# A change to a kernel

A Trainium2 kernel in raw Bass. Each change is traced through the code before it is run; then its result is given, and at the end why.

## The inputs

The reference program's inputs, by name, type and shape:

~~~text
r_item_emb_d128: float32 [2048, 128]
r_item_id: int32 [2048]
r_likes_level: int32 [2048]
r_views_level: int32 [2048]
r_item_seq: int32 [2048, 50]
L0_rec_item_table: float32 [91718, 128]
L0_rec_cate_table: float32 [11, 128]
L0_rec_mm_w: float32 [128, 128]
L0_rec_mm_b: float32 [128]
L0_rec_mm_ln_g: float32 [128]
L0_rec_mm_ln_b: float32 [128]
L0_rec_aw1: float32 [512, 64]
L0_rec_ab1: float32 [64]
L0_rec_aw2: float32 [64, 1]
L0_rec_ab2: float32 [1]
L0_rec_se_w1: float32 [5, 2]
L0_rec_se_b1: float32 [2]
L0_rec_se_w2: float32 [2, 5]
L0_rec_se_b2: float32 [5]
L0_rec_bil_W: float32 [4, 128, 128]
L0_rec_cross_K: float32 [2, 1920, 1920]
L0_rec_cross_bias: float32 [2, 1920]
L0_rec_w1: float32 [1920, 512]
L0_rec_b1: float32 [512]
L0_rec_ln1g: float32 [512]
L0_rec_ln1b: float32 [512]
L0_rec_w2: float32 [512, 256]
L0_rec_b2: float32 [256]
L0_rec_ln2g: float32 [256]
L0_rec_ln2b: float32 [256]
L0_rec_w3: float32 [256, 1]
L0_rec_b3: float32 [1]
~~~

## The kernel

This version passes the check below. Parts that the changes do not touch are left out, as marked.

~~~python
from contextlib import ExitStack
import concourse.bass as bass
from concourse import mybir
ALU = mybir.AluOpType
ACT = mybir.ActivationFunctionType
AX = mybir.AxisListType
F32 = mybir.dt.float32
F32R = mybir.dt.float32r
I32 = mybir.dt.int32
P = 128
EMB = 128
SEQ = 50
HID = 64
FIELDS = 5
FEATS = FIELDS + FIELDS * (FIELDS - 1) // 2
TILES = (4, 4, 4, 4)
# ... lines 17 to 20 left out
GRP = 10
SUB = 5
NG = SEQ // GRP
# ... lines 24 to 30 left out
SBUFS = 3
BANKS = 3
# ... lines 33 to 35 left out
DMA = 16
# ... lines 37 to 47 left out
for _name, _n in (("g1", 4), ("lb1", 4), ("g2", 2), ("lb2", 2), ("w3", 2 * TPC * TPC), ("cb", 2 * FEATS), ("ab1t", 1), ("aw2h", 2)):
# ... lines 49 to 51 left out
BLOCKS = 2 * FEATS * UNITS
STREAM = BLOCKS + FEATS
STEPS = 2 * FEATS
EARLY = 2
EXTRA = FEATS * UNITS
LEAD = 3
OPEN_TILES = 3
OPEN_STEPS = LEAD + NG * OPEN_TILES
EARLY_AT = OPEN_STEPS
# ... lines 61 to 69 stand in the diff
class Step:
# ... lines 71 to 81 stand in the diff
    plan[-1].last = True
    for k in range(FEATS):
        plan.append(Step(0, k, (0, EARLY), k * UNITS))
        plan[-1].early = True
    for c in range(CHUNKS):
# ... lines 87 to 92 stand in the diff
    where = group_steps()
# ... lines 94 to 112 stand in the diff
def link(eng, sem, ins):
    ins.then_inc(sem, 1)
    eng.wait_ge(sem, 1).then_inc(sem, -1)
def build(nc, idx_d, table_d, cate_d, embT_d, rows_d, cols_d, mmw_d, aw1_d, bil_d, kx_d, w1_d, w2_d, out_d, ntiles):
    assert sum(TILES) == ntiles
    with ExitStack() as ctx:
# ... lines 119 to 122 left out
        def sem(name):
            return ctx.enter_context(nc.semaphore(name))
        dnn_d = nc.dram_tensor("dnn_scratch", (ntiles, P, FEATS, P), F32, kind="Internal").ap()
        img_d = nc.dram_tensor("img_scratch", (ntiles, P, EMB), F32, kind="Internal").ap()
        xps = ps("xps", [P, BANKS + 1, 512])
        FCB = BANKS
# ... lines 129 to 135 stand in the diff
        spare = xps[:, 0:2, :].rearrange("p k n -> p (k n)")
        tps2 = spare[:, 0:SUB * P]
        gps2 = spare[:, SUB * P:(SUB + 1) * P]
        hscore2 = xps[:, 2, 0:GRP]
        x_at = -(-nc.sbuf_base // 32) * 32
        x1f = sb("x1f", [P, TPC, FEATS, P])
        x0f = sb("x0f", [P, TPC, FEATS, P])
        assert nc.sbuf_base == x_at + 8 * TPC * FEATS * P
        X1l = nc.alloc_sbuf_tensor_at("X1l", [P, TPC, FEATS, P], F32R, offset=x_at)
        X0l = nc.alloc_sbuf_tensor_at("X0l", [P, TPC, FEATS, P], F32R, offset=x_at + 4 * TPC * FEATS * P)
        X0h = sb("X0h", [P, TPC, FEATS, P], F32R)
        X1h = sb("X1h", [P, TPC, FEATS, P], F32R)
# ... lines 148 to 153 left out
        eT = sb("eT", [P, 2, SUB * P])
# ... lines 155 to 158 left out
        tT = sb("tT", [P, 2, P])
# ... lines 160 to 169 left out
        cb = tiny[:, 0:2]
# ... lines 171 to 183 left out
        tgt = sb("tgt", [P, EMB])
# ... lines 185 to 199 left out
        ident = sb("ident", [P, P])
# ... lines 201 to 216 left out
        def col(name, k, n=1):
            a, _ = COLS[name]
            return cols[:, a + k:a + k + n]
# ... lines 220 to 232 left out
        img_landed = [sem(f"img_landed{i}") for i in range(SBUFS)]
        act_done = sem("act_done")
# ... lines 235 to 242 left out
        x_ready = sem("x_ready")
        x0_free = sem("x0_free")
        bank_free = sem("bank_free")
# ... lines 246 to 250 left out
        feat_landed = [sem(f"feat_landed{i}") for i in range(SBUFS)]
        e_landed = [sem(f"e_landed{i}") for i in range(NG)]
        S_free = sem("S_free")
        tp_ready = sem("tp_ready")
        tp_free = sem("tp_free")
        tp2_ready = sem("tp2_ready")
        tp2_free = sem("tp2_free")
        eT_ready = sem("eT_ready")
        eT_free = sem("eT_free")
# ... lines 260 to 263 left out
        weighed = sem("weighed")
        e_free = sem("e_free")
        sum_done = sem("sum_done")
# ... lines 267 to 272 stand in the diff
        m_ready = sem("m_ready")
        fvar_ready = sem("fvar_ready")
        fsd_ready = sem("fsd_ready")
        tgt_ready = sem("tgt_ready")
        tT_ready = sem("tT_ready")
# ... lines 278 to 292 left out
        plan = make_plan()
        opening, early = plan[:EARLY_AT], plan[EARLY_AT:CHUNK_AT]
# ... lines 295 to 306 left out
        def by_tile(x, tiles):
            return x.rearrange("p (t b) -> p t b", b=P)[:, tiles[0]:tiles[1], :]
        def some(x, p):
            return x[:, p.tiles[0]:p.tiles[1], p.n, :]
        def fresh(p):
            return some((x1f, x0f)[p.layer], p)
        def e_sub(g, u, s):
            return e[:, g * GRP + 2 * s + u, :]
        block = ctx.enter_context(nc.Block())
        @block.sync
        def _(sp):
            sp.dma_start(idx_all[:], idx_d).then_inc(idx_in, DMA)
            sp.dma_start(dn[:].rearrange("p f b -> p (f b)"), embT_d).then_inc(img_in, DMA)
            sp.dma_start(mmw, mmw_d).then_inc(img_in, DMA)
            sp.dma_start(img_rows.rearrange("p q n -> p (q n)"), rows_d[:, 0:IMG_ROWS]).then_inc(img_in, DMA)
            sp.dma_start(rows[:], rows_d[:, IMG_ROWS:NROWS]).then_inc(consts_in, DMA)
            sp.dma_start(cols[:], cols_d).then_inc(consts_in, DMA)
            sp.dma_start(aw1, aw1_d.rearrange("(q p) n -> p q n", p=P)).then_inc(consts_in, DMA)
            sp.dma_start(bil[:], bil_d.rearrange("i d e -> d i e")).then_inc(late_in, DMA)
            sp.dma_start(w2[:], w2_d.rearrange("(k p) n -> p k n", p=P)).then_inc(late_in, DMA)
            for w in range(TOTAL):
# ... lines 328 to 331 left out
                sp.dma_start(raw[:, raw_slot(w), 0:width(w)], src).then_inc(raw_landed[raw_slot(w)], DMA)
            sp.wait_ge(out_stored, CHUNKS * DMA)
        @block.gpsimd
        def _(pool):
            nc.gpsimd.memset(ident[:], 0.0).then_inc(ident_z, 1)
# ... lines 337 to 339 left out
            pool.wait_ge(idx_in, DMA)
            def gather(dst, table, t, s, landed):
# ... lines 342 to 344 left out
                ).then_inc(landed, DMA)
# ... lines 346 to 352 left out
            for t in range(ntiles):
                for g in range(NG):
# ... lines 355 to 358 left out
                    for s in range(g * GRP, (g + 1) * GRP):
                        gather(e[:, s, :], table_d, t, s, e_landed[g])
                        if (s + 1) % (GRP if t < OPEN_TILES else SUB) == 0:
                            pool.wait_ge(e_landed[g], (t * GRP + s + 1 - g * GRP) * DMA)
        @block.tensor
        def _(pe):
            mm = nc.tensor.matmul
            def images():
                pe.wait_ge(img_in, 3 * DMA)
# ... lines 368 to 379 stand in the diff
                for s in range(SUB):
                    last = nc.tensor.transpose(tps2[:, s * P:(s + 1) * P], e_sub(g, 1, s), ident[:])
                if swing:
# ... lines 383 to 388 stand in the diff
                nc.tensor.transpose(gps, tgt[:], ident[:]).then_inc(tp_ready, 1)
            def hidden(shared=True):
                pe.wait_ge(te_ready, 1).then_inc(te_ready, -1)
                for a, b in ((0, 512), (512, SUB * P)):
                    if a and shared:
                        pe.wait_ge(hscore_free, 1).then_inc(hscore_free, -1)
                    for u in range(2):
                        last = mm(hsum[u * HID:(u + 1) * HID, a:b], A12[:], eT[:, u, a:b], start=True, stop=False)
                    if b == SUB * P:
                        last.then_inc(eT_free, 2)
                    for u in range(2):
                        last = mm(hsum[u * HID:(u + 1) * HID, a:b], A3[:], teT[:, u, a:b], start=False, stop=True)
                last.then_inc(h_ready, 1)
            def score(to=hscore):
                pe.wait_ge(hid_ready, 1).then_inc(hid_ready, -1)
                for s in range(SUB):
                    last = mm(to[:, 2 * s:2 * s + 2], hidT[:, s * P:(s + 1) * P], col("aw2h", 0, 2), start=True, stop=True)
                last.then_inc(score_ready, 1)
            def head_share(t):
                par = t % 2
                pe.wait_ge(tT_ready, 1).then_inc(tT_ready, -1)
                pe.wait_ge(bank4_free, 1).then_inc(bank4_free, -1)
                mm(mps[:, P:2 * P], A02[:], tT[:, par, :], start=True, stop=True)
                mm(mps[:, 2 * P:2 * P + 1], tT[:, par, :], avec[:], start=True, stop=True).then_inc(m_ready, 1)
# ... lines 413 to 418 left out
            def tail_turn(t):
                pe.wait_ge(se_ready, 1).then_inc(se_ready, -1)
                pe.wait_ge(tp_free, 1).then_inc(tp_free, -1)
                for f in range(FIELDS):
                    last = nc.tensor.transpose(tps[:, f * P:(f + 1) * P], S[:, t % SBUFS, f, :], ident[:])
                last.then_inc(tp_ready, 1)
            def tail_bilinear():
                pe.wait_ge(seT_ready, 1).then_inc(seT_ready, -1)
                pe.wait_ge(bank4_free, 1).then_inc(bank4_free, -1)
                for i in range(4):
                    last = mm(mps[:, i * P:(i + 1) * P], bil[:, i, :], dn[:, i, :], start=True, stop=True)
                last.then_inc(m_ready, 1)
# ... lines 431 to 438 stand in the diff
                pe.wait_ge(w_ready, 1).then_inc(w_ready, -1)
                for i in range(KG):
                    k = kg * KG + i
                    if p.n == 0:
                        pe.wait_ge(x_ready, 1).then_inc(x_ready, -1)
# ... lines 444 to 446 left out
                    m2 = mm(out, wl, Xh[:, a:b, k, :], start=False, stop=(k == FEATS - 1))
                    if i == 0:
                        m0.then_inc(split_free, 1)
                        if p.chunk and p.k == 0 and kg == 0:
# ... lines 451 to 455 left out
            def w1_products(c):
                T = TILES[c]
                assert T > 1
                tiles = [b for b in (0, 1, 3, 2) if b < T]
                whole = FEATS - LOOK if c == CHUNKS - 1 else FEATS
                order = [(k, b) for k in range(whole) for b in tiles] + [(k, b) for b in range(T) for k in range(whole, FEATS)]
                for k, b in order:
                    if b == 0:
                        pe.wait_ge(w_ready, 1).then_inc(w_ready, -1)
                        pe.wait_ge(x_ready, 1).then_inc(x_ready, -1)
                    if k == 0 and b < BANKS:
                        pe.wait_ge(bank_free, 1).then_inc(bank_free, -1)
# ... lines 468 to 486 left out
                for b in range(T, BANKS):
                    pe.wait_ge(bank_free, 1).then_inc(bank_free, -1)
# ... lines 489 to 511 left out
            def fc_w3(T):
                pe.wait_ge(bank4_free, 1).then_inc(bank4_free, -1)
                for js in pairs(T):
                    pe.wait_ge(g_ready, 1).then_inc(g_ready, -1)
                    for j in js:
                        for k in range(H2 // P):
                            last = mm(mps[0:T, 0:P], col("w3", (k * TPC + j) * TPC, T), g2T([j], k)[:, 0, :],
                                      start=(j == 0 and k == 0), stop=(j == T - 1 and k == H2 // P - 1))
                last.then_inc(logits_ready, 1)
            def opening_step(p):
                if p.summed:
                    pe.wait_ge(hscore_free, 1).then_inc(hscore_free, -1)
                    score(hscore2)
                if p.open:
                    hidden(shared=p.last)
                if p.pair is not None:
                    tail_bilinear()
                if p.lift is not None:
# ... lines 530 to 542 stand in the diff
                T, k = p.fc, p.k
                products(p, 0)
                if T and 2 <= k < T + 2:
                    fc_turn1(k - 2)
                if p.open:
                    hidden()
                if p.pair is not None:
                    tail_bilinear()
                if p.grp:
# ... lines 552 to 558 stand in the diff
                    fc_turn2(pairs(T)[0])
                if T > 2 and k == T + 4:
                    fc_turn2(pairs(T)[1])
                if T and k == T + 5:
                    fc_w3(T)
                products(p, 2)
                if T and 2 <= k < T + 2:
# ... lines 566 to 572 stand in the diff
            images()
            pe.wait_ge(ident_ok, 1)
            pe.wait_ge(consts_ok, 1)
            for p in opening:
                if p.lift == 0:
# ... lines 578 to 587 stand in the diff
                if j < T:
                    fc_turn1(j, j)
                if j:
                    fc_w2(j - 1, j - 1)
            for q, js in enumerate(pairs(T)):
# ... lines 593 to 595 left out
        def _(act):
            af = nc.scalar.activation
            def done(ins):
                link(act, act_done, ins)
            def images():
                act.wait_ge(img_var, 1).then_inc(img_var, -1)
                af(img_sd, img_mv[:, :, 1], ACT.Sqrt, bias=eps[:]).then_inc(img_sd_ready, 1)
                act.wait_ge(img_norm, 1).then_inc(img_norm, -1)
                flat = dn[:].rearrange("p t n -> p (t n)")
                af(flat, flat, ACT.Gelu).then_inc(img_gelu, 1)
                act.wait_ge(img_gelu, 1).then_inc(img_gelu, -1)
                act.dma_start(img_d.rearrange("t p n -> p t n"), dn[:]).then_inc(img_stored, DMA)
                act.wait_ge(img_stored, DMA)
# ... lines 609 to 620 stand in the diff
                if swing is not None:
                    af(tT[:, swing % 2, :], gps2, ACT.Copy).then_inc(tT_ready, 1)
                done(af(eT[:, 1, :], tps2, ACT.Copy))
                act.sem_inc(tp2_free, 1)
                act.sem_inc(eT_ready, 1)
            def copy_tT(t):
                act.wait_ge(tp_ready, 1).then_inc(tp_ready, -1)
                done(af(tT[:, t % 2, :], gps, ACT.Copy))
                act.sem_inc(tp_free, 1)
                act.sem_inc(tT_ready, 1)
            def exps(g):
                act.wait_ge(sc_ready, 1).then_inc(sc_ready, -1)
                if g:
                    af(corr[:, g:g + 1], nmax[:, g - 1:g], ACT.Exp, scale=-1.0, bias=nmax[:, g:g + 1])
                done(af(pw[:], sc[:, g, :], ACT.Exp, bias=nmax[:, g:g + 1], accum_out=gsum[:, g:g + 1]))
                act.sem_inc(p_ready, 1)
            def weigh(g):
                for s in range(GRP):
                    x = e[:, g * GRP + s, :]
                    last = af(x, x, ACT.Copy, scale=pw[:, s:s + 1])
                last.then_inc(weighed, 1)
            def tail_gate():
                act.wait_ge(gate_ready, 1).then_inc(gate_ready, -1)
                af(g5[:], g5[:], ACT.Exp, scale=-1.0).then_inc(gexp_ready, 1)
            def tail_copy(t, opened=False):
                if 0 < t <= TILES[0]:
                    act.wait_ge(dn_free, 1).then_inc(dn_free, -1)
                elif t:
                    act.wait_ge(dnn_stored, DMA * (t - TILES[0]))
# ... lines 650 to 653 left out
                else:
                    act.wait_ge(tp_ready, 1).then_inc(tp_ready, -1)
                    done(af(dn[:, 0:FIELDS, :].rearrange("p s b -> p (s b)"), tps, ACT.Copy))
                    act.sem_inc(tp_free, 1)
                act.sem_inc(S_free, 1)
                act.sem_inc(seT_ready, 1)
            def tail_store(t):
                act.wait_ge(dn_full, 1).then_inc(dn_full, -1)
                act.dma_start(dnn_d[t], dn[:, 0:FEATS, :]).then_inc(dnn_stored, DMA)
            def tail_hi(j):
                act.wait_ge(dn_full, 1).then_inc(dn_full, -1)
                af(X0h[:, j, :, :], dn[:, 0:FEATS, :], ACT.Copy).then_inc(hi_done, 1)
            def w_hi(w):
                rs, n = raw_slot(w), width(w)
                act.wait_ge(raw_landed[rs], DMA).then_inc(raw_landed[rs], -DMA)
                if w >= LOOK:
                    act.wait_ge(split_free, 1).then_inc(split_free, -1)
                af(Wh[:, split_slot(w), 0:n], raw[:, rs, 0:n], ACT.Copy).then_inc(hi_done, 1)
            def rows_load(c):
                act.wait_ge(x1_free, 1).then_inc(x1_free, -1)
                act.wait_ge(dnn_stored, DMA * (BASE[c] + TILES[c] - TILES[0]))
                for i, (a, b) in enumerate(LOADS):
                    act.dma_start(x1f[:, 0:TILES[c], a:b, :],
                                  dnn_d[BASE[c]:BASE[c] + TILES[c], :, a:b, :].rearrange("t p f b -> p t f b")).then_inc(rows_landed[i], DMA)
            def r_hi(c, k):
                for i, (a, _) in enumerate(LOADS):
                    if k == a:
                        act.wait_ge(rows_landed[i], c * DMA)
                act.wait_ge(x0_free, 1).then_inc(x0_free, -1)
                T = TILES[c]
                af(X0h[:, 0:T, k, :], x1f[:, 0:T, k, :], ACT.Copy).then_inc(hi_done, 1)
            def x_hi(p):
                act.wait_ge(xnew_ready, 1).then_inc(xnew_ready, -1)
                af(some((X1h, X0h)[p.layer], p), fresh(p), ACT.Copy).then_inc(xhi_done, 1)
            def fc_sd(T):
                act.wait_ge(fvar_ready, 1).then_inc(fvar_ready, -1)
                af(fsd[:, 0:T], fmv[:, 0:T, 1], ACT.Sqrt, bias=eps[:]).then_inc(fsd_ready, 1)
# ... lines 691 to 708 left out
            def fc_exp(c):
                T = TILES[c]
                act.wait_ge(logits_ready, 1).then_inc(logits_ready, -1)
                if c:
                    act.wait_ge(out_stored, c * DMA)
# ... lines 714 to 716 left out
            def fc_out(c):
                act.wait_ge(probs_ready, 1).then_inc(probs_ready, -1)
                act.dma_start(out_d[BASE[c]:BASE[c] + TILES[c], :], probs[0:TILES[c], :]).then_inc(out_stored, DMA)
            def load_table(func):
                done(af(warm, eps[:], func))
            def unit(w):
                if w + LOOK < TOTAL:
                    w_hi(w + LOOK)
            def opening_step(p):
                if p.fetch is not None:
                    head_fetch(p.fetch)
                if p.lift is not None:
                    tail_copy(p.lift, opened=True)
# ... lines 730 to 736 stand in the diff
                    copy_tT(p.swing)
                if p.gate is not None:
                    tail_gate()
                if p.summed:
                    exps(p.summed[1])
# ... lines 742 to 747 stand in the diff
                    r_hi(c, FEATS - 1)
                if T and k == T + 6:
                    fc_exp(c - 1)
                if T and k == T + 7:
                    fc_out(c - 1)
                if p.pair is not None:
                    tail_copy(p.pair)
                unit(p.first)
                if p.fetch is not None:
                    head_fetch(p.fetch)
                if p.summed:
                    exps(p.summed[1])
                    weigh(p.summed[1])
                if p.prev:
                    x_hi(p.prev)
                if p.gate is not None:
                    tail_gate()
                if p.grp:
                    copy_eT(0)
                unit(p.first + 1)
# ... lines 768 to 774 stand in the diff
                    fc_gelu2(pairs(T)[0])
# ... lines 776 to 785 stand in the diff
                for k in range(FEATS):
                    unit(EXTRA + c * STREAM + BLOCKS + k)
                    if k == 0:
                        x_hi(chunks[c][-1])
# ... lines 790 to 794 left out
            act.sem_inc(S_free, SBUFS)
            act.sem_inc(tp_free, 1)
            act.sem_inc(tp2_free, 1)
            act.sem_inc(eT_free, 2)
            act.wait_ge(consts_ok, 1).then_inc(consts_ok, -1)
            images()
            for p in opening:
                opening_step(p)
                if p.k == 6:
# ... lines 804 to 813 stand in the diff
            fc_sd(T)
            load_table(ACT.Gelu)
            for j in range(T):
# ... lines 817 to 820 left out
            for q, js in enumerate(pairs(T)):
# ... lines 822 to 826 left out
        def _(dve):
# ... lines 828 to 850 left out
            def head_aim(t):
                par, b = t % 2, t % SBUFS
                dve.wait_ge(img_landed[b], (t // SBUFS + 1) * DMA)
                dve.wait_ge(feat_landed[b], (t // SBUFS + 1) * (3 * DMA))
                done(v.tensor_tensor(tgt[:], S[:, b, 2, :], S[:, b, 3, :], ALU.add))
                dve.sem_inc(tgt_ready, 1)
                done(v.tensor_scalar(keep[:, par, :], idx_all[:, t, 0:SEQ], 0.0, None, ALU.not_equal))
                done(v.tensor_scalar(mbias[:, par, :], idx_all[:, t, 0:SEQ], 0.0, MASKED, ALU.is_equal, ALU.mult))
            def head_neg(t):
                par = t % 2
                dve.wait_ge(m_ready, 1).then_inc(m_ready, -1)
                done(v.tensor_scalar(negT[:, par, :], mps[:, P:2 * P], col("ab1t", 0), -1.0, ALU.add, ALU.mult))
                done(v.tensor_scalar(cb[:, par:par + 1], mps[:, 2 * P:2 * P + 1], aconst[:], None, ALU.add))
                dve.sem_inc(bank4_free, 1)
            def times_target(t):
                par = t % 2
                dve.wait_ge(eT_ready, 2).then_inc(eT_ready, -2)
                v.tensor_tensor(teT[:].rearrange("p u (s b) -> p (u s) b", b=P), eT[:].rearrange("p u (s b) -> p (u s) b", b=P),
                                tT[:, par:par + 1, :].to_broadcast([P, GRP, P]), ALU.mult).then_inc(te_ready, 1)
            def hidden_max(t):
                par = t % 2
                dve.wait_ge(h_ready, 1).then_inc(h_ready, -1)
                v.tensor_tensor(hidT[:].rearrange("p (s b) -> p s b", s=SUB), hsum.rearrange("p (s b) -> p s b", s=SUB),
                                negT[:, par:par + 1, :].to_broadcast([P, SUB, P]), ALU.max).then_inc(hid_ready, 1)
            def softmax_max(t, g, scores=hscore):
                par = t % 2
                k = slice(g * GRP, (g + 1) * GRP)
                dve.wait_ge(score_ready, 1).then_inc(score_ready, -1)
                done(v.scalar_tensor_tensor(out=sc[:, g, :], in0=scores, scalar=cb[:, par:par + 1], in1=keep[:, par, k],
                                            op0=ALU.add, op1=ALU.mult))
                dve.sem_inc(hscore_free, 1)
                done(v.tensor_tensor(sc[:, g, :], sc[:, g, :], mbias[:, par, k], ALU.add))
                done(v.tensor_reduce(gmax[:], sc[:, g, :], AX.X, ALU.max))
                before = nmax[:, g - 1:g] if g else -LEAST
                v.tensor_scalar(nmax[:, g:g + 1], gmax[:], -1.0, before, ALU.mult, ALU.min).then_inc(sc_ready, 1)
# ... lines 886 to 894 left out
            def history(t, g):
                par = t % 2
                softmax_sum(g)
                dve.wait_ge(weighed, 1).then_inc(weighed, -1)
                x = e[:, g * GRP:(g + 1) * GRP, :].rearrange("p s d -> p d s")
                done(v.tensor_reduce(hist[:] if g else acc[:, par, :], x, AX.X, ALU.add))
                dve.sem_inc(e_free, 1)
                if g:
                    done(v.scalar_tensor_tensor(out=acc[:, par, :], in0=acc[:, par, :], scalar=corr[:, g:g + 1],
                                                in1=hist[:], op0=ALU.mult, op1=ALU.add))
            def tail_fold(t):
# ... lines 906 to 921 left out
            def tail_gate_apply(t):
                b = t % SBUFS
                dve.wait_ge(gexp_ready, 1).then_inc(gexp_ready, -1)
                done(v.tensor_scalar(g5[:], g5[:], 1.0, None, ALU.add))
                done(v.reciprocal(g5[:], g5[:]))
                done(v.tensor_tensor(S[:, b, :, :], S[:, b, :, :],
                                     g5[:].rearrange("p (f o) -> p f o", o=1).to_broadcast([P, FIELDS, EMB]), ALU.mult))
                dve.sem_inc(se_ready, 1)
            def tail_pairs():
                dve.wait_ge(m_ready, 1).then_inc(m_ready, -1)
                at = FIELDS
                for i in range(4):
                    n = FIELDS - 1 - i
                    v.tensor_tensor(dn[:, at:at + n, :], dn[:, i + 1:FIELDS, :],
                                    mps[:, i * P:(i + 1) * P].rearrange("p (o b) -> p o b", o=1).to_broadcast([P, n, P]),
                                    ALU.mult).then_inc(dve_done, 1)
                    at += n
                dve.wait_ge(dve_done, 4).then_inc(dve_done, -4)
                dve.sem_inc(bank4_free, 1)
                dve.sem_inc(dn_full, 1)
            def tail_lo(j):
                dve.wait_ge(hi_done, 1).then_inc(hi_done, -1)
                hi = X0h[:, j, :, :].bitcast(F32)
                done(v.tensor_tensor(X0l[:, j, :, :], dn[:, 0:FEATS, :], hi, ALU.subtract))
                dve.sem_inc(dn_free, 1)
# ... lines 947 to 954 left out
            def r_lo(c, k):
                T = TILES[c]
                dve.wait_ge(hi_done, 1).then_inc(hi_done, -1)
                v.tensor_tensor(X0l[:, 0:T, k, :], x1f[:, 0:T, k, :], X0h[:, 0:T, k, :].bitcast(F32),
                                ALU.subtract).then_inc(x_ready, 1)
            def x_sum(p):
                v.tensor_tensor(fresh(p), some(X0h, p).bitcast(F32), some(X0l, p).bitcast(F32), ALU.add).then_inc(sum_done, 1)
# ... lines 962 to 968 stand in the diff
                dve.sem_inc(bank_free, 1)
                if p.layer == 1:
                    done(v.tensor_tensor(fresh(p), fresh(p), some(X1h, p).bitcast(F32), ALU.add))
                    done(v.tensor_tensor(fresh(p), fresh(p), some(X1l, p).bitcast(F32), ALU.add))
                dve.sem_inc(xnew_ready, 1)
                if p.k == STEPS - 1 and p.chunk + 1 < CHUNKS:
                    dve.sem_inc(x1_free, 1)
            def x_lo(p):
                Xh, Xl = ((X1h, X1l), (X0h, X0l))[p.layer]
                dve.wait_ge(xhi_done, 1).then_inc(xhi_done, -1)
                low = v.tensor_tensor(some(Xl, p), fresh(p), some(Xh, p).bitcast(F32), ALU.subtract)
                if not p.early:
                    low.then_inc(x_ready, 1)
            def unit(w):
                if w + LOOK < TOTAL:
                    w_lo(w + LOOK)
            def unit_out(w):
                if w + LOOK < TOTAL:
                    w_out()
# ... lines 988 to 1015 left out
            def h1_bias(b):
                done(v.tensor_tensor(h1[:, b, :], xps[:, b, :], row("b1"), ALU.add))
                dve.sem_inc(bank_free if b < BANKS else bank4_free, 1)
            def h1_rest(c):
# ... lines 1020 to 1022 left out
                if TILES[c] < BANKS:
                    dve.sem_inc(bank_free, BANKS - TILES[c])
            def opening_step(p):
# ... lines 1026 to 1029 left out
                if p.open:
                    hidden_max(p.open[0])
                if p.grp:
                    times_target(p.grp[0])
                if p.pair is not None:
                    tail_pairs()
                if p.gate is not None:
                    tail_gate_apply(p.gate)
                if p.summed:
                    history(*p.summed)
                if p.fold is not None:
                    tail_fold(p.fold)
                if p.aim is not None:
# ... lines 1043 to 1048 stand in the diff
                if c and k == 0:
                    r_lo(c, FEATS - 1)
                if prev:
                    x_sum(prev)
                if p.summed:
                    softmax_max(*p.summed)
                if T and k == 0:
                    h1_rest(c - 1)
                unit(p.first)
                if prev:
                    x_scale(prev)
                unit_out(p.first)
                if T and 3 <= k < T + 3:
                    fc_bias2(k - 3)
                if p.neg is not None:
                    head_neg(p.neg)
                if prev:
                    x_end(prev)
# ... lines 1067 to 1069 left out
                if p.open:
                    hidden_max(p.open[0])
                if p.summed:
                    history(*p.summed)
                unit(p.first + 1)
# ... lines 1075 to 1094 stand in the diff
                    head_aim(p.aim)
                if T and k == 0:
                    for j in range(T):
# ... lines 1098 to 1105 left out
            def w1_stage(c):
                for k in range(FEATS):
                    if k == 0:
                        x_sum(chunks[c][-1])
                        x_scale(chunks[c][-1])
                        x_end(chunks[c][-1])
                    if k == FEATS - 1 and c + 1 < CHUNKS:
                        dve.wait_ge(mm_done, 1).then_inc(mm_done, -1)
                        h1_bias(0)
                    unit(EXTRA + c * STREAM + BLOCKS + k)
                    unit_out(EXTRA + c * STREAM + BLOCKS + k)
                    if k == 0:
                        x_lo(chunks[c][-1])
# ... lines 1119 to 1125 stand in the diff
            dve.wait_ge(consts_in, (NCONST - 1) * DMA)
            done(v.tensor_tensor(A02[:, 0:HID], aw1[:, 0, :], aw1[:, 2, :], ALU.add))
            done(v.tensor_copy(A02[:, HID:2 * HID], A02[:, 0:HID]))
            part = x1f[:, 0, 2, 0:HID]
# ... lines 1130 to 1137 left out
            done(v.tensor_scalar(col("cb", 0, FEATS), col("cb", 0, FEATS), 1.0, None, ALU.add))
            dve.sem_inc(consts_ok, 2)
            dve.wait_ge(idx_in, DMA)
            images()
            for p in opening:
                opening_step(p)
                if p.k == 6:
                    for w in range(LOOK):
                        w_lo(w)
# ... lines 1147 to 1156 stand in the diff
                dve.wait_ge(mm_done, 1).then_inc(mm_done, -1)
                h1_bias(j)
                fc_stats(j, h1[:, j, :])
            if T < BANKS:
                dve.sem_inc(bank_free, BANKS - T)
# ... lines 1162 to 1169 left out
def kernel(**inputs):
# ... lines 1171 to 1175 left out
    tiles = batch // P
# ... lines 1177 to 1204 left out
    for name, a in host.items():
        a = np.ascontiguousarray(a)
        arrays[f"in_{name}"] = a
        args.append(nc.dram_tensor(f"in_{name}", a.shape, mybir.dt.from_np(a.dtype), kind="ExternalInput").ap())
# ... lines 1209 to 1212 left out
~~~

## The check

Each version is built for the chip and then run in the instruction-level simulator with its race detector on. The run must end, and the outputs must be finite and agree with the reference within bounds. A version can fail by a data race, a semaphore race, a deadlock, NaN or inf, wrong values, a read of memory that it has not written, or a refusal by the build. The simulator fills memory that was never written with NaN and refuses most reads of bytes that still belong to an earlier tile.

## Change 1, to the kernel above

~~~diff
--- before.py
+++ after.py
@@ -61,9 +61,8 @@
 CHUNK_AT = EARLY_AT + FEATS
 def group_steps():
     where = [[LEAD + NG * j + g for g in range(NG)] for j in range(OPEN_TILES)]
-    where.append([EARLY_AT + k for k in (1, 3, 5, 7, 9)])
-    where.append([EARLY_AT + k for k in (11, 13)] + [CHUNK_AT + k for k in (1, 3, 5)])
-    where += [[CHUNK_AT + k for k in ks] for ks in ((7, 8, 9, 11, 12), (14, 15, 16, 17, 18), (20, 21, 22, 23, 24))]
+    where += [[EARLY_AT + 2 * (NG * j + g) for g in range(NG)] for j in range(3)]
+    where += [[CHUNK_AT + FEATS + NG * j + g for g in range(NG)] for j in range(2)]
     for c in range(1, CHUNKS - 1):
         where += [[CHUNK_AT + STEPS * c + 1 + 6 * j + g for g in range(NG)] for j in range(4)]
     return where
@@ -71,11 +70,14 @@
     def __init__(self, chunk, k, tiles=None, first=None):
         self.chunk, self.k, self.tiles, self.first = chunk, k, tiles, first
         self.layer, self.n = (None, None) if chunk is None else divmod(k, FEATS)
-        self.early = self.last = False
+        self.early = self.half = self.last = False
+        self.takes_bank2 = chunk == 0 and k == FEATS + 2
+        self.to_bank2 = False
+        self.bank = None if chunk is None else self.n % BANKS
         self.prev = None
-        self.grp = self.open = self.summed = None
+        self.grp = self.timed = self.open = self.scored = self.summed = None
         self.fetch = self.aim = self.swing = self.share = self.neg = None
-        self.fold = self.gate = self.lift = self.pair = None
+        self.fold = self.gate = self.lift = self.pair = self.spread = None
         self.fc = TILES[chunk - 1] if chunk else 0
 def make_plan():
     plan = [Step(None, k) for k in range(OPEN_STEPS)]
@@ -87,6 +89,9 @@
         for k in range(STEPS):
             tiles = (EARLY if c == 0 and k < FEATS else 0, TILES[c])
             plan.append(Step(c, k, tiles, EXTRA + c * STREAM + k * UNITS))
+    for i, p in enumerate(plan[EARLY_AT:EARLY_AT + 2 * FEATS]):
+        p.half, p.bank = True, i % 2
+        p.to_bank2 = i == 2 * (FEATS - 1)
     for p, q in zip(plan, plan[1:]):
         if p.chunk is not None and q.chunk == p.chunk:
             q.prev = p
@@ -94,19 +99,37 @@
     assert len(where) == sum(TILES)
     for t, ks in enumerate(where):
         for g, k in enumerate(ks):
-            plan[k].grp = plan[k + 1].open = plan[k + 2].summed = (t, g)
-            assert plan[k].chunk is None or plan[k].swing is None
-        s, last = ks[0], ks[-1]
-        if s < OPEN_STEPS:
+            if plan[k].half:
+                opened = k + 2
+                scored = opened + 1 if plan[opened].half else opened
+            else:
+                opened = scored = k + 1
+                if plan[opened].half:
+                    scored = opened + 1
+                elif plan[opened].chunk is None and not plan[opened].last:
+                    scored = None
+            summed = k + 2 if scored is None else scored + 1
+            plan[k].grp = plan[k + 1 if plan[k].half else k].timed = (t, g)
+            assert plan[opened].open is plan[summed].summed is None
+            plan[opened].open = plan[summed].summed = (t, g)
+            if scored is not None:
+                assert plan[scored].scored is None
+                plan[scored].scored = (t, g)
+        s = ks[0]
+        if s < OPEN_STEPS or t == OPEN_TILES:
             fetch, aim, swing = max(s - 5, 0), s - 3, s - 2
+        elif s <= CHUNK_AT + STEPS:
+            fetch, aim, swing = s - 6, s - 4, s - 2
         else:
             fetch, aim, swing = s - 6, s - 4, s - 1
             assert plan[swing].grp is None
-        plan[fetch].fetch = plan[aim].aim = plan[swing].swing = plan[s - 1].share = plan[s].neg = t
-        plan[last + 2].fold = plan[last + 3].gate = plan[last + 4].lift = plan[last + 5].pair = t
+        plan[fetch].fetch = plan[aim].aim = plan[swing].swing = plan[s - 1].share = t
+        plan[s + 1 if plan[s].half else s].neg = t
+        gate = summed if plan[summed].half else summed + 1
+        plan[summed].fold = plan[gate].gate = plan[gate + 1].lift = plan[gate + 2].pair = t
+        plan[gate + 3 if plan[gate + 2].half else gate + 2].spread = t
         if t >= SBUFS:
-            lifted = where[t - SBUFS][-1] + 4
-            assert fetch > (lifted if lifted < OPEN_STEPS else lifted + 1)
+            assert any(p.pair == t - SBUFS for p in plan[:fetch])
     return plan
 LOADS = ((0, 8), (8, FEATS))
 SPLITS = {4: (0, 1), 5: (2, 3), 6: (4,), 7: (5,), 8: (6,), 9: (7,), 10: (8, 9), 11: (10,), 12: (11,), 13: (12,), 14: (13,)}
@@ -129,7 +152,9 @@
         mps = xps[:, FCB, :]
         aps = ps("aps", [P, 2 * 512])
         tps = aps[:, 0:SUB * P]
-        gps = aps[:, SUB * P:(SUB + 1) * P]
+        gps = aps[:, 6 * P:7 * P]
+        tps6 = aps[:, 0:6 * P]
+        tps4 = xps[:, 2, 0:4 * P]
         hps = ps("hps", [P, 2 * 512])
         hsum = hps[:, 0:SUB * P]
         hscore = hps[:, SUB * P:SUB * P + GRP]
@@ -267,6 +292,7 @@
         scaled = sem("scaled")
         hid_ready = sem("hid_ready")
         hscore_free = sem("hscore_free")
+        bank2_free = sem("bank2_free")
         score_ready = sem("score_ready")
         lo_done = sem("lo_done")
         bank4_free = sem("bank4_free")
@@ -368,12 +394,15 @@
                 for t in range(ntiles):
                     last = mm(xps[:, t // 4, (t % 4) * P:(t % 4 + 1) * P], dn[:, t, :], mmw, start=True, stop=True)
                 last.then_inc(img_mm, 1)
-            def transposes(t, g, u):
+            def transposes(t, g, u, swing=False):
                 if u == 0:
                     pe.wait_ge(e_landed[g], (t + 1) * (DMA * GRP))
                 pe.wait_ge(tp_free, 1).then_inc(tp_free, -1)
                 for s in range(SUB):
                     last = nc.tensor.transpose(tps[:, s * P:(s + 1) * P], e_sub(g, u, s), ident[:])
+                if swing:
+                    pe.wait_ge(tgt_ready, 1).then_inc(tgt_ready, -1)
+                    last = nc.tensor.transpose(gps, tgt[:], ident[:])
                 last.then_inc(tp_ready, 1)
             def transposes2(t, g, swing):
                 pe.wait_ge(tp2_free, 1).then_inc(tp2_free, -1)
@@ -383,6 +412,16 @@
                     pe.wait_ge(tgt_ready, 1).then_inc(tgt_ready, -1)
                     last = nc.tensor.transpose(gps2, tgt[:], ident[:])
                 last.then_inc(tp2_ready, 1)
+            def transposes10(t, g, swing):
+                pe.wait_ge(e_landed[g], (t + 1) * (DMA * GRP))
+                pe.wait_ge(tp_free, 1).then_inc(tp_free, -1)
+                for i in range(GRP):
+                    out = tps6[:, i * P:(i + 1) * P] if i < 6 else tps4[:, (i - 6) * P:(i - 5) * P]
+                    last = nc.tensor.transpose(out, e_sub(g, i // SUB, i % SUB), ident[:])
+                if swing:
+                    pe.wait_ge(tgt_ready, 1).then_inc(tgt_ready, -1)
+                    last = nc.tensor.transpose(gps, tgt[:], ident[:])
+                last.then_inc(tp_ready, 1)
             def head_turn():
                 pe.wait_ge(tgt_ready, 1).then_inc(tgt_ready, -1)
                 pe.wait_ge(tp_free, 1).then_inc(tp_free, -1)
@@ -431,8 +470,10 @@
             def products(p, kg):
                 Xh, Xl = (X0h, X0l) if p.layer == 0 else (X1h, X1l)
                 a, b = p.tiles
-                out = by_tile(xps[:, p.n % BANKS, :], p.tiles)
-                if kg == 0:
+                out = by_tile(xps[:, p.bank, :], p.tiles)
+                if kg == 0 and p.takes_bank2:
+                    pe.wait_ge(bank2_free, 1).then_inc(bank2_free, -1)
+                elif kg == 0:
                     pe.wait_ge(bank_free, 1).then_inc(bank_free, -1)
                 w = p.first + kg
                 high, low = split_slot(w), raw_slot(w)
@@ -530,13 +571,29 @@
                     tail_turn2(p.lift)
                 if p.last:
                     transposes(*p.grp, 0)
-                    transposes(*p.grp, 1)
+                    transposes(*p.grp, 1, p.swing is not None)
                     score()
                 elif p.grp:
                     transposes(*p.grp, 0)
                     transposes2(*p.grp, p.swing is not None)
                 elif p.swing is not None:
                     head_turn()
+                if p.share is not None:
+                    head_share(p.share)
+            def half_step(p):
+                products(p, 0)
+                if p.scored:
+                    score()
+                if p.open:
+                    hidden()
+                if p.lift is not None:
+                    tail_turn(p.lift)
+                if p.grp:
+                    transposes10(*p.grp, p.swing is not None)
+                products(p, 1)
+                products(p, 2)
+                if p.pair is not None:
+                    tail_bilinear()
                 if p.share is not None:
                     head_share(p.share)
             def step(p):
@@ -552,7 +609,7 @@
                     transposes(*p.grp, 0)
                 products(p, 1)
                 if p.grp:
-                    transposes(*p.grp, 1)
+                    transposes(*p.grp, 1, p.swing is not None)
                 elif p.swing is not None:
                     head_turn()
                 if T and k == T + 3:
@@ -566,7 +623,7 @@
                     fc_w2(k - 2)
                 if p.share is not None:
                     head_share(p.share)
-                if p.open:
+                if p.scored:
                     score()
                 if p.lift is not None:
                     tail_turn(p.lift)
@@ -578,10 +635,10 @@
                     pe.wait_ge(late_in, 2 * DMA)
                 opening_step(p)
             for p in early:
-                step(p)
+                half_step(p)
             for c in range(CHUNKS):
                 for p in chunks[c]:
-                    step(p)
+                    (half_step if p.half else step)(p)
                 w1_products(c)
             T = TILES[-1]
             for j in range(T + 1):
@@ -609,12 +666,25 @@
             def head_fetch(t):
                 b = t % SBUFS
                 act.dma_start(S[:, b, 3, :], img_d[t]).then_inc(img_landed[b], DMA)
-            def copy_eT(u):
+            def copy_eT(u, swing=None):
                 act.wait_ge(tp_ready, 1).then_inc(tp_ready, -1)
                 act.wait_ge(eT_free, 1).then_inc(eT_free, -1)
+                if swing is not None:
+                    af(tT[:, swing % 2, :], gps, ACT.Copy).then_inc(tT_ready, 1)
                 done(af(eT[:, u, :], tps, ACT.Copy))
                 act.sem_inc(tp_free, 1)
                 act.sem_inc(eT_ready, 1)
+            def copy_eT10(swing):
+                act.wait_ge(tp_ready, 1).then_inc(tp_ready, -1)
+                act.wait_ge(eT_free, 2).then_inc(eT_free, -2)
+                if swing is not None:
+                    af(tT[:, swing % 2, :], gps, ACT.Copy).then_inc(tT_ready, 1)
+                flat = eT[:].rearrange("p u n -> p (u n)")
+                af(flat[:, 0:6 * P], tps6, ACT.Copy).then_inc(act_done, 1)
+                af(flat[:, 6 * P:GRP * P], tps4, ACT.Copy).then_inc(act_done, 1)
+                act.wait_ge(act_done, 2).then_inc(act_done, -2)
+                act.sem_inc(tp_free, 1)
+                act.sem_inc(eT_ready, 2)
             def copy_eT2(swing):
                 act.wait_ge(tp2_ready, 1).then_inc(tp2_ready, -1)
                 act.wait_ge(eT_free, 1).then_inc(eT_free, -1)
@@ -730,7 +800,7 @@
                 if p.grp:
                     copy_eT(0)
                     if p.last:
-                        copy_eT(1)
+                        copy_eT(1, p.swing)
                     else:
                         copy_eT2(p.swing)
                 elif p.swing is not None:
@@ -742,6 +812,29 @@
                     weigh(p.summed[1])
                 if p.pair is not None:
                     tail_hi(p.pair)
+            def half_step(p):
+                unit(p.first)
+                if p.fetch is not None:
+                    head_fetch(p.fetch)
+                if p.summed:
+                    exps(p.summed[1])
+                    weigh(p.summed[1])
+                unit(p.first + 1)
+                if p.prev:
+                    x_hi(p.prev)
+                unit(p.first + 2)
+                if p.gate is not None:
+                    tail_gate()
+                if p.spread is not None and p.spread < TILES[0]:
+                    tail_hi(p.spread)
+                elif p.spread is not None:
+                    tail_store(p.spread)
+                if p.lift is not None:
+                    tail_copy(p.lift)
+                if p.grp:
+                    copy_eT10(p.swing)
+                    if p.to_bank2:
+                        act.sem_inc(bank2_free, 1)
             def step(p):
                 c, k, T = p.chunk, p.k, p.fc
                 if c and k == 0:
@@ -768,7 +861,7 @@
                 if T and 2 <= k < T + 2:
                     fc_gelu1(k - 2)
                 if p.grp:
-                    copy_eT(1)
+                    copy_eT(1, p.swing)
                 elif p.swing is not None:
                     copy_tT(p.swing)
                 if T and k == T + 3:
@@ -776,10 +869,8 @@
                 if T > 2 and k == T + 4:
                     fc_gelu2(pairs(T)[1])
                 unit(p.first + 2)
-                if p.pair is not None and p.pair < TILES[0]:
-                    tail_hi(p.pair)
-                elif p.pair is not None:
-                    tail_store(p.pair)
+                if p.spread is not None:
+                    tail_store(p.spread)
                 if T and k in (1, T + 2):
                     fc_sd(T)
             def w1_stage(c):
@@ -804,10 +895,10 @@
                     for w in range(LOOK):
                         w_hi(w)
             for p in early:
-                step(p)
+                half_step(p)
             for c in range(CHUNKS):
                 for p in chunks[c]:
-                    step(p)
+                    (half_step if p.half else step)(p)
                 w1_stage(c)
             T = TILES[-1]
             load_table(ACT.Sqrt)
@@ -962,7 +1053,7 @@
             def x_scale(p):
                 dve.wait_ge(sum_done, 1).then_inc(sum_done, -1)
                 dve.wait_ge(mm_done, 1).then_inc(mm_done, -1)
-                v.scalar_tensor_tensor(out=fresh(p), in0=by_tile(xps[:, p.n % BANKS, :], p.tiles), scalar=col("cb", p.k),
+                v.scalar_tensor_tensor(out=fresh(p), in0=by_tile(xps[:, p.bank, :], p.tiles), scalar=col("cb", p.k),
                                        in1=fresh(p), op0=ALU.add, op1=ALU.mult).then_inc(scaled, 1)
             def x_end(p):
                 dve.wait_ge(scaled, 1).then_inc(scaled, -1)
@@ -1043,6 +1134,44 @@
                     head_aim(p.aim)
                 if p.pair is not None:
                     tail_lo(p.pair)
+            def half_step(p):
+                prev = p.prev
+                if p.summed:
+                    softmax_max(*p.summed)
+                unit(p.first)
+                unit_out(p.first)
+                if prev:
+                    x_sum(prev)
+                    x_scale(prev)
+                    x_end(prev)
+                unit(p.first + 1)
+                unit_out(p.first + 1)
+                if p.timed:
+                    times_target(p.timed[0])
+                if p.neg is not None:
+                    head_neg(p.neg)
+                if p.open and not p.grp:
+                    hidden_max(p.open[0])
+                if prev:
+                    x_lo(prev)
+                unit(p.first + 2)
+                unit_out(p.first + 2)
+                if p.open and p.grp:
+                    hidden_max(p.open[0])
+                if p.summed:
+                    history(*p.summed)
+                if p.fold is not None:
+                    tail_fold(p.fold)
+                if p.gate is not None:
+                    tail_gate_apply(p.gate)
+                if p.aim is not None:
+                    head_aim(p.aim)
+                if p.spread is not None:
+                    tail_pairs()
+                    if p.spread < TILES[0]:
+                        tail_lo(p.spread)
+                    if p.spread == TILES[0] - 1:
+                        dve.sem_inc(x_ready, FEATS)
             def step(p):
                 c, k, T = p.chunk, p.k, p.fc
                 prev = p.prev
@@ -1075,20 +1204,16 @@
                 if prev:
                     x_lo(prev)
                 unit_out(p.first + 1)
-                if p.pair is not None:
+                if p.spread is not None:
                     tail_pairs()
-                if p.grp:
-                    times_target(p.grp[0])
+                if p.timed:
+                    times_target(p.timed[0])
                 unit(p.first + 2)
                 unit_out(p.first + 2)
                 if T and k == T + 6:
                     fc_probs(c - 1)
                 if p.gate is not None:
                     tail_gate_apply(p.gate)
-                if p.pair is not None and p.pair < TILES[0]:
-                    tail_lo(p.pair)
-                    if p.pair == TILES[0] - 1:
-                        dve.sem_inc(x_ready, FEATS)
                 if p.fold is not None:
                     tail_fold(p.fold)
                 if p.aim is not None:
@@ -1119,7 +1244,7 @@
                     if c + 1 < CHUNKS:
                         for r in SPLITS.get(k, ()):
                             r_lo(c + 1, r)
-            dve.sem_inc(bank_free, BANKS)
+            dve.sem_inc(bank_free, 2)
             dve.sem_inc(bank4_free, 1)
             dve.sem_inc(hscore_free, 1)
             done(v.memset(eps[:], EPS))
@@ -1147,10 +1272,10 @@
                         w_out()
             dve.sem_inc(x_ready, FEATS)
             for p in early:
-                step(p)
+                half_step(p)
             for c in range(CHUNKS):
                 for p in chunks[c]:
-                    step(p)
+                    (half_step if p.half else step)(p)
                 w1_stage(c)
             c, T = CHUNKS - 1, TILES[-1]
             for j in range(T):
~~~

### Trace

1. Hunks in order.
   - `group_steps`: new steps for tiles 3 to 6.
   - `Step`: `half`, `bank`, `takes_bank2`, `to_bank2`, `timed`, `scored`, `spread`.
   - `make_plan`: thirty half steps with banks `i % 2`; open, scored, summed, gate, lift, pair and spread placed anew.
   - PSUM views: `gps` moves to aps columns 768:896; `tps6` covers aps columns 0:768; `tps4` covers xps bank 2.
   - `bank2_free` is new.
   - PE: swing inside `transposes`, new `transposes10`, `products` takes `p.bank`, new `half_step`.
   - ACT: `copy_eT` with swing, `copy_eT10`, `half_step`; `step` stores on `spread`.
   - DVE: `x_scale` takes `p.bank`, new `half_step`, `step` loses `tail_lo` and `sem_inc(x_ready, FEATS)`, initial `bank_free` is 2.

2. Numbers. FEATS = 15, OPEN_STEPS = EARLY_AT = 18, CHUNK_AT = 33, STEPS = 30. `products` runs for kg 0, 1, 2, so UNITS = 3 and KG = 5. Half steps are plan[18:48]. Tile groups: t3 at 18..26 even, t4 at 28..36, t5 at 38..46, t6 at 48..52, t7 at 53..57, t8 at 64..68. The tile count is 3+3+2+4+4 = 16, so the assert holds.

3. Do open, scored or summed collide? k=16: opened 17, scored 17, summed 18. k=17: 18, 19, 20. k=18: 20, 21, 22. k=44: 46, 47, 48. k=46: 48, 48, 49. k=48: 49, 49, 50. All are distinct, so the asserts pass. The fetch assert: t=6 fetches at 42 and t=3 has its pair at 32; it holds too.

4. Bank counts. `bank_free` starts at 2. Step 20 needs x_end of 18, which DVE runs in step 19. Step 50 (k = 17) takes `bank2_free` instead, so step 51 needs 31 x_ends, the last being that of step 48, the owner of bank 0. Step 53 needs x_end of 50, owner of bank 2. `to_bank2` is i = 28, plan[46], which has grp (5,4), and ACT increments after `act.wait_ge(act_done, 2)`. The bank handover is ordered.

5. Could `tps4` at step 18 hit `hscore2`, also in bank 2? In step 17 PE writes `hscore2`, then `hidden(shared=p.last)` waits `hscore_free`, which DVE gives after reading it. The transposes follow on PE. `spare` in banks 0 and 1: the `te_ready` wait in step 17 is met only after DVE's `eT_ready` wait of 2, hence after the ACT copies of step 16. `gps2` is covered by `tT_ready` in `head_share` at 17. Those reads are over before products(18).

6. Is mps paired? PE: bilinear(1) then share(3) at 17, bilinear(2) at 22, share(4) at 27, bilinear(3) at 32, share(5) at 37. DVE: tail_pairs 17, head_neg 19, tail_pairs 23, head_neg 29, tail_pairs 33, head_neg 39. The two orders agree, each holding `bank4_free` in turn.

7. `transposes10` writes six blocks into aps and four into bank 2; the outputs at columns 0..767 and 0..511 are 128 wide, so each stays inside a bank. ACT reads both under `tp_ready`, with `eT_free` 2 matched by `last.then_inc(eT_free, 2)`. Step 18: hidden(2,4) gives the 2, copy_eT10 takes it, DVE at 19 takes `eT_ready` 2, PE at 20 takes `te_ready`. Progress is possible here.

8. `hi_done` is shared by weight units and tails. ACT half step: three `unit`s, then `tail_hi`. DVE half step: three `unit`s, then `tail_lo`. Same order, so no mixing. But the tail now comes after all three units of its step, which matters wherever PE needs that tail.

9. Where does PE need it? For tile 3: last group 26, opened 28, scored 29, summed 30. plan[30] is half, so gate = 30, lift = 31, pair = 32. plan[32] is half, so spread = 33. Step 33 is `Step(0, 0, (2, 4), 45)`, the first product step that reads tiles 2 and 3 of X0h and X0l.

10. The x_ready count. DVE gives FEATS = 15 before the early loop; early step 18 has n = 0 and takes all 15 through
    `if p.n == 0: pe.wait_ge(x_ready, 1).then_inc(x_ready, -1)`.
    Early steps add none: `if not p.early: low.then_inc(x_ready, 1)`. At step 33, n = 0 again, and x_ready is 0. The only source is `if p.spread == TILES[0] - 1: dve.sem_inc(x_ready, FEATS)`, at the very end of DVE half step 33. Before the change the pair, and this increment, fell in step 32 (27 + 5).

11. Can DVE reach that end while PE is held? DVE step 33 begins with `unit(45)`, w_lo(45+LOOK), whose body is left out; the ACT side gives `hi_done` for it. Independent of that body, the visible `tail_lo(3)` waits `hi_done` from `tail_hi(3)`, and ACT reaches that only after unit(45), unit(46) and unit(47).

12. Can ACT pass these? `w_hi(w + LOOK)` does
    `if w >= LOOK: act.wait_ge(split_free, 1).then_inc(split_free, -1)`.
    Calls for units 0..44 have taken 45. unit(45) needs the 46th, unit(47) the 48th. PE gives one per products call: `if i == 0: m0.then_inc(split_free, 1)`. Calls 0..44 give 45. The 46th is attached to m0 of products(33, 0), which stands behind the x_ready wait of its i = 0.

13. Is there slack in `split_free`? The printed start values are S_free, tp_free, tp2_free, eT_free, bank_free, bank4_free and hscore_free; none is for split_free, though some lines are left out. The guard `w >= LOOK` already grants the first LOOK fills. A slack of three would be required to reach tail_hi(3). TOTAL does not end the stream here, since chunks 1 to 3 are still to come.

14. The cycle: PE waits x_ready in products(33,0); x_ready waits for DVE tail_lo(3); that waits hi_done from ACT; ACT is at unit(45) waiting split_free; split_free waits for m0 of products(33,0). TensorE issues its matmuls in program order, so none of step 33's later m0 can supply it. The Trainium skill names an unsatisfiable set of semaphore waits as a usual cause of a hang.

15. Is tile 2 caught likewise? Its spread is 23, and the x_ready wait for its data is at 33, so it is harmless. For k = 15 (step 48), x_lo of step 47 runs before `unit(first+2)` and serves the fifteenth wait only, while the first fourteen are already given. That one moves.

16. Later parts: step 52 has pair and spread together for t5, and tail_copy(5) waits for tail_store(4) from step 43; ordered, though step 33 comes first.

17. Weighing: no race, illegal operand or build check was found in the steps before 33. The circular wait at step 33 holds on every schedule, unless unseen lines seed split_free with three or more. The forecast is a deadlock at the first second-half product step.

Verdict before the run: it deadlocks (chance of passing: 6 in 100).

### Result

The version deadlocked.

~~~text
DeadlockException: Deadlock detected!
simulate(): machine quiescent with 5 timeline(s) still parked — deadlock:
  Core 0: DVE waits for ACT, ACT waits for PE, PE waits for DVE.
  Core 0: DVE is stuck at I-19717 (EventSemaphore, just before kernel.py:1041): hi_done (Sem129) is 0 and must be >= 1. ACT I-15086 (Activation, kernel.py:741) would add 1, but comes 1 instruction after I-15085, where ACT is stuck; 462 more instructions would add to it.
  Core 0: ACT is stuck at I-15085 (EventSemaphore, just before kernel.py:741): split_free (Sem128) is 0 and must be >= 1. PE I-5272 (Matmult, kernel.py:486) would add 1, but comes 1 instruction after I-5271, where PE is stuck; 419 more instructions would add to it.
  Core 0: PE is stuck at I-5271 (EventSemaphore, just before kernel.py:486): x_ready (Sem131) is 0 and must be >= 1. DVE I-19752 (EventSemaphore, just before kernel.py:970) would add 15, but comes 35 instructions after I-19717, where DVE is stuck; 165 more instructions would add to it.
  Core 0: SP is stuck at I-158 (EventSemaphore, just before kernel.py:358): w_free (Sem124) is 0 and must be >= 1. PE I-5274 (Matmult, kernel.py:488) would add 1, but comes 3 instructions after I-5271, where PE is stuck; 419 more instructions would add to it.
  Core 0: PL is stuck at I-1895 (EventSemaphore, just before kernel.py:368): e_free (Sem159) is 0 and must be >= 1. DVE I-19791 (EventSemaphore, just before kernel.py:994) would add 1, but comes 74 instructions after I-19717, where DVE is stuck; 58 more instructions would add to it.
~~~

## Trying a fix

Steps 9 to 14 found it: x_ready at I-5271, hi_done at I-19717 and split_free at I-15085 are their three waits, closed by tile 3's spread in step 33. The repair must give those 15 increments before step 33, so the spread joins its pair in step 32.

~~~diff
--- before.py
+++ after.py
@@ -128,5 +128,5 @@
         gate = summed if plan[summed].half else summed + 1
         plan[summed].fold = plan[gate].gate = plan[gate + 1].lift = plan[gate + 2].pair = t
-        plan[gate + 3 if plan[gate + 2].half else gate + 2].spread = t
+        plan[gate + 3 if plan[gate + 2].half and gate + 3 != CHUNK_AT else gate + 2].spread = t
         if t >= SBUFS:
             assert any(p.pair == t - SBUFS for p in plan[:fetch])
~~~

In step 32 ACT runs `tail_hi(3)` and DVE `tail_lo(3)` after their three units, whose split_free comes from earlier products, so hi_done keeps its order. ACT now waits dn_full before `copy_eT10` of group (4, 2); PE reaches `tail_bilinear` without that copy, and DVE times it only in step 33. Only tile 3 moves. The larger risk is a fault hidden in steps 33 to 52, such as the bank 2 handover or the change to full steps. Chance of passing: 77 in 100.

The patched version passed the check.

The pass confirms that giving tile 3's tail in step 32 cures the fault; it was not run on a chip. Given up is that tile's half step between pair and spread. Two wordings need correction. "must give those 15 increments before step 33": issuing them in step 33 ahead of `unit(45)` would also avoid this cycle. "comes from earlier products": units 42 to 44 need releases 43 to 45, from step 32's own three products.

## Why change 1 failed

The rule comes from the code and the message: no wait may depend on work queued behind itself. The first reader of tile 3's rows needs its second batch of increments before it can release any further weight slot, so that batch may not stand behind a refill which needs such a release.

In the original kernel the tail fell in step 32 (27 + 5), where the refills ahead of it drew on step 32's own products, and none of those waited for the tail. A chip would hang too, since PE matmuls start in program order.

The trace in hindsight. Steps 10 to 14 decided it, and the count of 45 releases in step 12 holds. The "now" in step 8 misleads: in the old `step` too, `tail_hi` and `tail_lo` came after all three units; what changed is the step they fall in. Step 13 rested on left-out lines for the start value of `split_free`; the message shows it at 0 with ACT parked, so any slack was below the three needed. Step 11 left the body of `w_lo` open; DVE was parked on `hi_done`, likely there, before `tail_lo(3)`. The trace named no second fault, and the patched version met none.

To carry over. When a schedule change moves a producer later, check whether it now stands behind work that needs a release from instructions queued after its consumer's wait. Here that work was a refill, and the release was attached to the first matmul behind the wait.
